# Graph attention layer over sorted edges with residual sum and layer norm

A Trainium2 kernel in Tile, and a series of changes to it. Each change is traced through the code, then its result is given.

A first phase computes key and value rows of all nodes into the DRAM table `kv_tab` and prepares receiver offsets while the pool `nodes` is open. The main part then walks 269 units of up to six 128-edge tiles: GpSimd gathers `kv` rows eight units ahead, TensorE computes the edge MLP and the queries at edges, ScalarE applies Silu, and VectorE forms scores and messages. Messages are summed per group of 16 tiles by one-hot matmuls, joined to a running total, added to `x`, normalized and written by SP. Tile's tracking orders accesses and slot releases, with manual dependencies between PSUM bank users, and the loop stands inside `tc.manual_schedule()`. A check of the receiver ranges selects a general fallback after the loop.

## The inputs

The reference program's inputs, by name, type and shape:

~~~text
x: float32 [6250, 128]
src: int32 [206250]
dst: int32 [206250]
edge_attr_32: float32 [206250, 32]
edge_attr_32_n2: float32 [206250, 32]
edge_weight: float32 [206250]
L0_gnn_rad_W1: float32 [32, 128]
L0_gnn_rad_b1: float32 [128]
L0_gnn_rad_W2: float32 [128, 128]
L0_gnn_rad_b2: float32 [128]
L0_gnn_sph_W1: float32 [32, 128]
L0_gnn_sph_b1: float32 [128]
L0_gnn_sph_W2: float32 [128, 128]
L0_gnn_sph_b2: float32 [128]
L0_gnn_Wq: float32 [128, 128]
L0_gnn_Wk: float32 [128, 128]
L0_gnn_Wv: float32 [128, 128]
~~~

## The kernel

This version passes the check below.

~~~python
import math
from contextlib import ExitStack
import numpy as np
import concourse.bass as bass
import concourse.tile as tile
from concourse import mybir
from concourse.bass import ds
from concourse.masks import make_identity
from concourse._compat import with_exitstack
F32 = mybir.dt.float32
BF16 = mybir.dt.bfloat16
U8 = mybir.dt.uint8
I32 = mybir.dt.int32
AF = mybir.ActivationFunctionType
OP = mybir.AluOpType
AX = mybir.AxisListType
PSUM = bass.MemoryType.PSUM
DRAM = bass.MemoryType.DRAM
SP = mybir.EngineType.SP
WAIT = mybir.DependencyInfo(mybir.DependencyClass.Sync, mybir.DependencyReason.DATA)
P = 128
N = 6250
D = 128
HEADS = 8
HD = D // HEADS
R = 32
E = 206250
GT = 16
QT = 4
NQ = GT // QT
NG = math.ceil(E / (P * GT))
NT = NG * GT
EG = P * GT
EQ = P * QT
QUADS = math.ceil(E / EQ)
NB = math.ceil(N / P)
NBC = 7
ROWS = (NB + 1) * P
W = 32
LB = 4
U = 6
XU = 6
MSGS = 7
RING = 10
CHECK = 20
XL = 3
NEIGHBORS = 16.0
EPS = 1e-5
SCALE = 1.0 / (math.sqrt(HD) * NEIGHBORS)
@with_exitstack
def gnn_kernel(ctx, tc, x, src, dst, weight, edges, rad_W1, rad_b1, rad_W2, rad_b2,
               sph_W1, sph_b1, sph_W2, sph_b2, Wq, Wk, Wv, out):
    nc = tc.nc
    const = ctx.enter_context(tc.tile_pool(name="const", bufs=1))
    dram = ctx.enter_context(tc.tile_pool(name="dram", bufs=1, space=DRAM))
    kv_tab = dram.tile([NB * P, 2 * D], F32, name="kv_tab")
    rel_lin = dram.tile([NT, P], BF16, name="rel_lin")
    acc = dram.tile([ROWS, D], F32, name="acc")
    wkv = const.tile([P, 2 * D], F32, name="wkv")
    wq = const.tile([P, D], F32, name="wq")
    dst_i = const.tile([P, NT], I32, name="dst_i")
    src_i = const.tile([P, NT], I32, name="src_i")
    src_x = const.tile([P, math.ceil(XU * U / GT) * GT], I32, name="src_x")
    scale = const.tile([P, NT], F32, name="scale")
    w1 = const.tile([P, D], F32, name="w1")
    w2 = const.tile([P, 2, D], F32, name="w2")
    b1 = const.tile([P, 2], F32, name="b1")
    b2 = const.tile([P, 2], F32, name="b2")
    bsum = const.tile([P, 1], F32, name="bsum")
    brow = const.tile([3, QT, D], BF16, name="brow")
    onesb = const.tile([3, P], BF16, name="onesb")
    ident = const.tile([P, P], F32, name="ident")
    col = const.tile([P, P], F32, name="col")
    row = const.tile([P, 1], F32, name="row")
    roww = const.tile([P, 1], F32, name="roww")
    ones = const.tile([P, P], F32, name="ones")
    eps = const.tile([P, 1], F32, name="eps")
    rel = const.tile([P, NT], F32, name="rel")
    gb_i = const.tile([1, NG], I32, name="gb_i")
    off = const.tile([P, NG, NQ], F32, name="off")
    rowq = const.tile([P, NG], F32, name="rowq")
    rowp = const.tile([P, NG], F32, name="rowp")
    gb = const.tile([P, NG], F32, name="gb")
    step = const.tile([P, NG - 1], F32, name="step")
    ends = const.tile([P, 8], F32, name="ends")
    general = const.tile([1, 1], I32, name="general")
    gp = ctx.enter_context(tc.tile_pool(name="group", bufs=2))
    ep = ctx.enter_context(tc.tile_pool(name="edge", bufs=2))
    aux = ctx.enter_context(tc.tile_pool(name="aux", bufs=1, space=PSUM))
    side = aux.tile([P, QT * P], F32, name="side")
    colp, rowwp = side[:, :P], side[:, P:P + 1]
    alphas = side[:, 2 * P:2 * P + U * HEADS].rearrange("p (t h) -> p t h", h=HEADS)
    def unit_of(name, bufs, width=D):
        return ep.tile([P, U, width], F32, name=name, bufs=bufs)
    def gather(o, table, index):
        return nc.gpsimd.indirect_dma_start(
            out=o, out_offset=None, in_=table,
            in_offset=bass.IndirectOffsetOnAxis(ap=index, axis=0))
    turn_of_quads = ((0, 0), (0, 1), (0, 2), (1, 0), (0, 3), (1, 2), (1, 1), (2, 0), (1, 3), (2, 1), (2, 2), (2, 3))
    order = [(b + g) * NQ + j for b in range(0, NG, 3) for g, j in turn_of_quads if (b + g) * NQ + j < QUADS]
    order[-7:] = [*range((NG - 2) * NQ, (NG - 1) * NQ), QUADS - 1, QUADS - 3, QUADS - 2]
    units = []
    for a, *rest in (order[i:i + 3] for i in range(0, len(order), 3)):
        units.append([a * QT + t for t in range(QT)])
        if rest:
            b, c = rest
            units[-1] += [b * QT, b * QT + 1]
            units.append([c * QT + t for t in range(QT)] + [b * QT + 2, b * QT + 3])
    UNITS = len(units)
    layers = [[(unit[0] // QT, 0), (unit[0] // QT, 1)] for unit in units]
    for v in range(1, UNITS, 2):
        b = units[v][-1] // QT
        layers[max(v - 2, 0)].append((b, 0))
        layers[v - 1].append((b, 1))
    group_of = [[t // GT for t in unit] for unit in units]
    first = [min(v for v in range(UNITS) if g in group_of[v]) for g in range(NG)]
    last = [max(v for v in range(UNITS) if g in group_of[v]) for g in range(NG)]
    place_of = {t: (v, k) for v, unit in enumerate(units) for k, t in enumerate(unit)}
    r_of = {}
    feats_of, relb_of, act_of, kv_of, hot_of, hotT_of, x_of, q_of, msg_of = ({} for _ in range(9))
    po_of, part_of, to_of, tot_of, xT_of, y0_of, kq_of, pick_of, pq_of, pw_of = ({} for _ in range(10))
    def tiles_in(ps, v):
        return ps.rearrange("p (t d) -> p t d", d=D)[:, :len(units[v])]
    def gathers(v, mark=None):
        kv = unit_of("kv", RING, 2 * D)
        for k, t in enumerate(units[v]):
            o = gather(kv[:, k, :], kv_tab, src_i[:, t:t + 1])
            if mark is not None and k == 0:
                tc.add_manual_dep(o.ins, mark.ins.name, WAIT, reason="no gather ahead of TensorE")
        kv_of[v] = kv
    def load_feats(g):
        feats_of[g] = gp.tile([P, EG // 2], F32, name="feats", bufs=3)
        nc.sync.dma_start(feats_of[g], edges[g])
    def quads_in(g):
        return min(NQ, QUADS - g * NQ)
    def load_rel(g):
        relb_of[g] = gp.tile([P, EQ], BF16, name="relb")
        r = rel_lin[g * GT:(g + 1) * GT, :].rearrange("(j t) e -> j (t e)", j=NQ)
        nc.sync.dma_start(relb_of[g], r[:, None, :].to_broadcast([NQ, W, EQ]))
    def pick(g):
        n = quads_in(g)
        pick_of[g] = gp.tile([P, NQ, W], F32, name="pick")
        nc.vector.tensor_tensor(
            pick_of[g][:, :n, :], colp[:, None, :W].to_broadcast([P, n, W]),
            off[:, g, :n, None].to_broadcast([P, n, W]), op=OP.is_equal)
    def turn_q(g, pt):
        n = quads_in(g)
        o = nc.tensor.matmul(pt[:, :n * W], x_of[g], pick_of[g][:, :n, :], start=True, stop=True)
        xT_of[g] = gp.tile([P, P], F32, name="xT")
        return o, lambda: nc.vector.tensor_copy(xT_of[g][:, :n * W], pt[:, :n * W])
    def make_q(g, pt):
        n = quads_in(g) * W
        o = nc.tensor.matmul(pt[:n, :D], xT_of[g][:, :n], wq, start=True, stop=True)
        q_of[g] = gp.tile([P, D], F32, name="q")
        return o, lambda: nc.vector.tensor_copy(q_of[g][:n, :], pt[:n, :D])
    def one_hots_T(g):
        hotT_of[g] = gp.tile([P, EQ], F32, name="hotT")
        nc.vector.tensor_tensor(hotT_of[g], relb_of[g], rowwp.to_broadcast([P, EQ]),
                                op=OP.is_equal)
    def rows_from(table, at):
        return table.bitcast(U8).rearrange("n b -> (n b)")[ds(at, P * D * 4)].rearrange(
            "(p b) -> p b", p=P)
    def load_x(g):
        r_of[g] = nc.values_load(gb_i[:1, g:g + 1], engines=(SP,), min_val=0, max_val=(N - P) * D * 4,
                                 skip_runtime_bounds_check_because="the table is clamped to it")
        x_of[g] = gp.tile([P, D], F32, name="x", bufs=XL + 4)
        nc.sync.dma_start(x_of[g].bitcast(U8), rows_from(x, r_of[g]))
    manual = ctx.enter_context(ExitStack())
    manual.enter_context(tc.manual_schedule())
    nc.sync.dma_start(src_x, src[:, :math.ceil(XU * U / GT) * GT])
    nc.scalar.dma_start(wkv[:, :D], Wk)
    nc.scalar.dma_start(wkv[:, D:], Wv)
    nc.scalar.dma_start(wq, Wq)
    make_identity(nc, ident)
    nc.gpsimd.iota(col, pattern=[[1, P]], base=0, channel_multiplier=0,
                   allow_small_or_imprecise_dtypes=True)
    nc.gpsimd.iota(row, pattern=[[1, 1]], base=0, channel_multiplier=1,
                   allow_small_or_imprecise_dtypes=True)
    nc.vector.memset(ones, 1.0)
    nc.vector.memset(eps, EPS)
    lit = const.tile([P, 1], F32, name="lit")
    nc.scalar.activation(lit, eps, AF.Silu)
    nc.vector.memset(ends, 0.0)
    nc.vector.memset(onesb, 1.0)
    with tc.tile_pool(name="nodes", bufs=1) as nodes, \
            tc.tile_pool(name="nodes_ps", bufs=2, space=PSUM) as nps:
        chunks = [(c, min(QT, NB - c)) for c in range(0, NB, QT)]
        xs_of = {}
        smalls = []
        for i, (w, b, bb) in enumerate(((rad_W2, rad_b1, rad_b2), (sph_W2, sph_b1, sph_b2))):
            smalls += [(w2[:, i, :], w), (b1[:, i:i + 1], b[:, None]), (b2[:, i:i + 1], bb[:, None])]
        for i, w in enumerate((rad_W1, sph_W1, rad_W1, sph_W1)):
            smalls.append((w1[i * R:(i + 1) * R, :], w))
        def load_nodes(k):
            c, n = chunks[k]
            xs = ep.tile([P, EQ], F32, name=("act", "act_b")[k % 2], bufs=4).rearrange("p (t d) -> p t d", d=D)
            xs_of[k, "nodes"] = xs
            full = min(n, N // P - c)
            if full > 0:
                nc.sync.dma_start(xs[:, :full, :],
                                  x[c * P:(c + full) * P, :].rearrange("(p n) d -> p n d", p=P))
            if full < n:
                nc.vector.memset(xs[:, full, :], 0.0)
                nc.sync.dma_start(xs[:N - (c + full) * P, full, :], x[(c + full) * P:, :])
        def gather_x(v):
            xs_of[v, "x"] = xs = unit_of("msg", MSGS)
            for k, t in enumerate(units[v]):
                gather(xs[:, k, :], x, src_x[:, t:t + 1])
        def turn(k, a, n):
            pt = nps.tile([P, QT, P], F32, name="pt", bufs=3)
            for i in range(n):
                nc.tensor.transpose(pt[:, i, :], xs_of[k][:, a + i, :], ident)
            xT_of[k, a] = nodes.tile([P, QT, P], F32, name="xT", bufs=4)
            nc.scalar.activation(xT_of[k, a][:, :n, :], pt[:, :n, :], AF.Copy)
        def k_and_v(k, a, n):
            if a == 0:
                kv_of[k] = unit_of("kv", RING, 2 * D)
            for h in range(0, n, 2):
                m = min(2, n - h)
                pk = nps.tile([P, 2, 2 * D], F32, name="pk", bufs=3)
                for i in range(m):
                    nc.tensor.matmul(pk[:, i, :], xT_of[k, a][:, h + i, :], wkv, start=True, stop=True)
                nc.vector.tensor_copy(kv_of[k][:, a + h:a + h + m, :], pk[:, :m, :])
            return kv_of[k]
        def store(k, kvs):
            c, n = chunks[k]
            nc.sync.dma_start(kv_tab[c * P:(c + n) * P, :].rearrange("(p n) d -> p n d", p=P),
                              kvs[:, :n, :])
        weights = nodes.tile([P, NT], F32, name="weights")
        qb = nodes.tile([P, NG, NQ], F32, name="qb")
        relT = nodes.tile([P, math.ceil(NT / P), P], BF16, name="relT")
        df = nodes.tile([1, NG * NQ], F32, name="df")
        b_in = nodes.tile([3, 2, D], F32, name="b_in")
        b_left = nodes.tile([3, D], F32, name="b_left")
        b_part = nodes.tile([3, D], BF16, name="b_part")
        b_all = nodes.tile([3, D], F32, name="b_all")
        b_row = nodes.tile([3, 3], F32, name="b_row")
        for i, b in enumerate((rad_b2, sph_b2)):
            smalls.append((b_in[:, i, :], b[None, :].to_broadcast([3, D])))
        def bias_rows():
            nc.vector.tensor_tensor(b_left, b_in[:, 0, :], b_in[:, 1, :], op=OP.add)
            for i in range(3):
                nc.vector.tensor_copy(b_part, b_left)
                nc.vector.tensor_scalar(b_row[:, i:i + 1], row[:3], float(i), None, op0=OP.is_equal)
                if i == 0:
                    nc.vector.tensor_scalar(b_all, b_part, b_row[:, 0:1], None, op0=OP.mult)
                else:
                    nc.vector.scalar_tensor_tensor(b_all, b_part, b_row[:, i:i + 1], b_all,
                                                   op0=OP.mult, op1=OP.add)
                if i < 2:
                    nc.vector.tensor_tensor(b_left, b_left, b_part, op=OP.subtract)
            nc.vector.tensor_copy(brow, b_all[:, None, :].to_broadcast([3, QT, D]))
        def firsts():
            nc.vector.tensor_copy(df, dst_i[:1, ::QT])
        def starts():
            pq = nps.tile([P, NG * NQ], F32, name="pb", bufs=1)
            nc.tensor.matmul(pq, ones[:1, :], df, start=True, stop=True)
            nc.vector.tensor_scalar(qb.rearrange("p g j -> p (g j)"), pq, float(N - W), 0.0,
                                    op0=OP.min, op1=OP.max)
        def receivers(part):
            g = slice(part * NG // 4, (part + 1) * NG // 4)
            t = slice(g.start * GT, g.stop * GT)
            relv = rel[:, t].rearrange("p (g j t) -> p g j t", j=NQ, t=QT)
            nc.vector.tensor_copy(rel[:, t], dst_i[:, t])
            nc.vector.tensor_tensor(
                relv, relv, qb[:, g, :, None].to_broadcast([P, g.stop - g.start, NQ, QT]),
                op=OP.subtract)
        def tables():
            nc.vector.tensor_scalar(gb, qb[:, :, 0], float(N - P), None, op0=OP.min)
            nc.vector.tensor_scalar(gb_i, gb[:1], float(D * 4), None, op0=OP.mult)
            load_x(0)
            for j in range(NQ):
                b = slice(j * W, (j + 1) * W)
                nc.vector.tensor_scalar(roww[b, :], row[b, :], float(j * W), None, op0=OP.subtract)
                nc.vector.tensor_tensor(rowq[b], qb[b, :, j], gb[b], op=OP.subtract)
            nc.vector.tensor_scalar(rowq, rowq, roww, None, op0=OP.add)
            nc.vector.tensor_tensor(off, gb[:, :, None].to_broadcast([P, NG, NQ]), qb, op=OP.subtract)
            nc.vector.tensor_scalar(off, off, row, None, op0=OP.add)
            nc.vector.tensor_copy(rowwp, roww)
            nc.vector.tensor_copy(colp, col)
        def steps():
            nc.vector.tensor_tensor(step, gb[:, 1:], gb[:, :NG - 1], op=OP.subtract)
            nc.vector.tensor_scalar(rowp[:, 1:], step, -1.0, row, op0=OP.mult, op1=OP.add)
            nc.vector.memset(rowp[:, :1], -1.0)
        def turn_rel(t):
            n = min(P, NT - t)
            pt = nps.tile([P, QT, P], F32, name="pt", bufs=3)
            nc.tensor.transpose(pt[:n, 0, :], rel[:, t:t + n], ident)
            nc.scalar.activation(relT[:n, t // P, :], pt[:n, 0, :], AF.Copy)
        def store_rel(a, b):
            for i, n in ((slice(a, min(b, NT // P)), P), (slice(NT // P, b), NT % P)):
                if i.start < i.stop:
                    t = slice(i.start * P, i.start * P + (i.stop - i.start) * n)
                    nc.sync.dma_start(rel_lin[t, :].rearrange("(n p) e -> p n e", p=n), relT[:n, i, :])
        def first_rel():
            turn_rel(0)
            store_rel(0, 1)
        AHEAD = RING - 2
        beside = {3: [firsts], 4: [starts], 5: [lambda: receivers(0)], 6: [tables],
                  7: [first_rel], 11: [steps]}
        q0 = []
        def first_q(f):
            q0.append(nps.tile([P, NG * NQ], F32, name="pb", bufs=1)[:, :D])
            f(0, q0[-1])[1]()
        n = len(chunks)
        beside.update({n + 1: [lambda: pick(0)], n + 2: [lambda: first_q(turn_q)],
                       n + 3: [lambda: one_hots_T(0)], n + 4: [lambda: first_q(make_q)], n + 5: [bias_rows]})
        for part in range(1, 4):
            beside.setdefault(7 + part, []).append(lambda part=part: receivers(part))
        for v in range(XU):
            gather_x(v)
        warm = nps.tile([P, NG * NQ], F32, name="pb", bufs=1)
        for _ in range(12):
            nc.tensor.transpose(warm[:, :P], ident, ident)
        for k in range(8):
            load_nodes(k)
            if k == 5:
                nc.sync.dma_start(dst_i, dst)
        work = [((k, "nodes"), 0, n) for k, (c, n) in enumerate(chunks)]
        for v in range(XU):
            work += [((v, "x"), a, min(QT, U - a)) for a in range(0, U, QT)]
        turn(*work[0])
        turn(*work[1])
        for i, (k, a, n) in enumerate(work):
            if i + 2 < len(work):
                turn(*work[i + 2])
            kvs = k_and_v(k, a, n)
            for o, w in smalls[i:i + 1]:
                nc.scalar.dma_start(o, w)
            if i >= len(chunks):
                kv_of[k[0]] = kvs
                t = (i - len(chunks) + 1) * P
                if t < NT:
                    turn_rel(t)
                for f in beside.get(i, []):
                    f()
                continue
            store(i, kvs)
            if i + 8 < len(chunks):
                load_nodes(i + 8)
            if i == 4:
                nc.sync.dma_start(src_i, src)
            for f in beside.get(i, []):
                f()
            if i == len(chunks) - 1:
                load_rel(0)
                load_feats(0)
                nc.sync.dma_start(weights, weight)
        for v in range(XU, AHEAD):
            gathers(v)
        nc.vector.tensor_tensor(bsum, b2[:, 0:1], b2[:, 1:2], op=OP.add)
        store_rel(1, math.ceil(NT / P))
        full = UNITS // 8 * 8
        for v in list(range(8)) + list(range(full, UNITS)):
            for k in range(0, len(units[v]), QT):
                m = min(QT, len(units[v]) - k)
                i, t = v * U + k, units[v][k]
                o, w = scale[:, i:i + m], weights[:, t:t + m]
                if v < 8:
                    o, w = (a[:, :full * U].rearrange("p (c t) -> p c t", t=8 * U)[:, :, b:b + m]
                            for a, b in ((scale, i), (weights, t)))
                nc.vector.tensor_scalar(o, w, SCALE, None, op0=OP.mult)
    with tc.tile_pool(name="ps", bufs=1, space=PSUM) as pp:
        def one_hots(g):
            hot_of[g] = gp.tile([P, GT, W], F32, name="hot", bufs=3)
            nc.vector.tensor_tensor(
                hot_of[g], rel[:, g * GT:(g + 1) * GT, None].to_broadcast([P, GT, W]),
                colp[:, None, :W].to_broadcast([P, GT, W]), op=OP.is_equal)
        readers = {}
        def after(o, mark, reason):
            tc.add_manual_dep(o.ins, mark.ins.name, WAIT, reason=reason)
        def behind(o, *banks):
            for bank in banks:
                if bank in readers:
                    after(o, readers.pop(bank), "a bank has one user at a time")
        def hidden_of(ph, k, q, i):
            g, j = divmod(q, NQ)
            r, c = 2 * R * (j // 2) + i * R, EQ * (j % 2)
            o = nc.tensor.matmul(ph[:, k, :], w1[r:r + R, :], feats_of[g][r:r + R, c:c + EQ],
                                 start=True, stop=True)
            behind(o, "ph%d" % k)
        def q_at_edges(v, part):
            for k in part:
                t = units[v][k]
                g, j = divmod(t // QT, NQ)
                b = slice(j * W, (j + 1) * W)
                o = nc.tensor.matmul(tiles_in(pq_of[v], v)[:, k], hotT_of[g][b, t % QT * P:(t % QT + 1) * P],
                                     q_of[g][b, :], start=True, stop=True)
                behind(o, "pq%d" % (k // QT))
        def hidden(s, v=None):
            ph = pp.tile([P, 3, EQ], F32, name="ph", bufs=1)
            for k, (q, i) in enumerate(layers[s][:3]):
                if v is not None and k == 2:
                    q_at_edges(v, range(QT))
                hidden_of(ph, k, q, i)
            if v is not None:
                q_at_edges(v, range(len(layers[s][:3]) // 3 * QT, len(units[v])))
            return ph
        def silu(ps, k, q, i):
            act = ep.tile([P, EQ], F32, name="act" if k < 2 else "act_b", bufs=4)
            readers["ph%d" % k] = nc.scalar.activation(act, ps[:, k, :], AF.Silu, bias=b1[:, i:i + 1])
            act_of[q, i] = act
        def silus(s, ph):
            for k, (q, i) in enumerate(layers[s][:3]):
                silu(ph, k, q, i)
        def weigh(v):
            n = len(units[v])
            for k in range(0, n, QT):
                m = min(QT, n - k) * D
                o = nc.tensor.matmul(pw_of[v][:, k * D:k * D + m], onesb,
                                     brow.rearrange("p t d -> p (t d)")[:, :m], start=True, stop=False)
                behind(o, "pw%d" % (k // QT))
            for k, t in enumerate(units[v]):
                for i in range(2):
                    o = nc.tensor.matmul(tiles_in(pw_of[v], v)[:, k],
                                         act_of[t // QT, i][:, t % QT * P:(t % QT + 1) * P], w2[:, i, :],
                                         start=False, stop=(i == 1 and k in (QT - 1, n - 1)))
            return o
        def multiply(v):
            kq_of[v] = unit_of("kq", 2)
            n = len(units[v])
            o = nc.vector.tensor_tensor(kq_of[v][:, :n], tiles_in(pq_of[v], v), kv_of[v][:, :n, :D],
                                        op=OP.mult)
            readers["pq0"] = readers["pq1"] = o
        def weigh_scores(v):
            m = kq_of[v][:, :len(units[v])]
            o = nc.vector.tensor_tensor(m, tiles_in(pw_of[v], v), m, op=OP.mult)
            readers["pw0"] = readers["pw1"] = o
        def scores(v):
            n = len(units[v])
            alpha = alphas[:, :n, :]
            nc.vector.tensor_reduce(alpha, kq_of[v][:, :n].rearrange("p t (h e) -> p t h e", e=HD),
                                    AX.X, OP.add)
            nc.vector.tensor_tensor(alpha, alpha,
                                    scale[:, v * U:v * U + n, None].to_broadcast([P, n, HEADS]), op=OP.mult)
            return alpha
        def messages(v, alpha):
            n = len(units[v])
            msg_of[v] = unit_of("msg", MSGS)
            nc.vector.tensor_tensor(
                msg_of[v][:, :n].rearrange("p t (h e) -> p t h e", e=HD),
                kv_of[v][:, :n, D:].rearrange("p t (h e) -> p t h e", e=HD),
                alpha[:, :, :, None].to_broadcast([P, n, HEADS, HD]), op=OP.mult)
        def message(t):
            v, k = place_of[t]
            return msg_of[v][:, k, :]
        def sum_quads(g, po, bank):
            for t in range(QT):
                for j in range(NQ):
                    o = nc.tensor.matmul(po[j * W:(j + 1) * W, :], hot_of[g][:, j * QT + t, :],
                                         message(g * GT + j * QT + t), start=(t == 0), stop=(t == QT - 1))
                    behind(o, bank)
            return o
        def wide_one_hots(q):
            t = slice(q * QT, (q + 1) * QT)
            d = gp.tile([P, QT], F32, name="d", bufs=NQ)
            nc.vector.tensor_copy(d, dst_i[:, t])
            nc.vector.tensor_scalar(d, d, gb[:, q // NQ:q // NQ + 1], None, op0=OP.subtract)
            hot_of[q, "wide"] = ep.tile([P, EQ], F32, name="wide", bufs=3).rearrange(
                "p (t r) -> p t r", r=P)
            nc.vector.tensor_tensor(hot_of[q, "wide"], d[:, :, None].to_broadcast([P, QT, P]),
                                    colp[:, None, :].to_broadcast([P, QT, P]), op=OP.is_equal)
        def sum_wide(po, t, start=False, stop=False):
            q = t // QT
            return nc.tensor.matmul(po, hot_of[q, "wide"][:, t % QT, :], message(t),
                                    start=start, stop=stop)
        def place(g):
            to = to_of[g] = gp.tile([P, 2, P], F32, name="to" if g < NG - 1 else "to_end",
                                    bufs=2 if g < NG - 1 else 1)
            if g < NG - 1:
                nc.vector.tensor_scalar(to[:, 0, :], colp, rowq[:, g:g + 1], None, op0=OP.is_equal)
            nc.vector.tensor_scalar(to[:, 1, :], colp, rowp[:, g:g + 1], None, op0=OP.is_equal)
        def part_sums(g, po):
            n = quads_in(g) * W
            part_of[g] = gp.tile([P, D], F32, name="part")
            return nc.vector.tensor_copy(part_of[g][:n, :], po[:n, :])
        def sum_group(g, ph, bank):
            n, part, to = quads_in(g) * W, part_of[g], to_of[g]
            o = nc.tensor.matmul(ph, to[:n, 0, :], part[:n, :], start=True, stop=(g == 0))
            behind(o, bank)
            if g:
                nc.tensor.matmul(ph, to[:, 1, :], tot_of[g - 1], start=False, stop=True)
            tot_of[g] = gp.tile([P, D], F32, name="tot")
        def totals(g, ph):
            nc.vector.tensor_copy(tot_of[g], ph)
            return add_x(g, ph)
        def first_of(g):
            return max(g - (g - (NG - LB)) % LB, 0)
        def add_x(g, total):
            start = first_of(g)
            if g == start:
                y0_of[g] = (gp.tile([P, LB, D], F32, name="y0"), gp.tile([P, LB, 2], F32, name="mv"))
            return nc.vector.tensor_tensor(y0_of[start][0][:, g - start, :], total, x_of[g], op=OP.add)
        def moments(g):
            y0, mv = y0_of[first_of(g)]
            k = g - first_of(g)
            st = gp.tile([P, 6], F32, name="st")
            nc.vector.bn_stats(st, y0[:, k, :])
            nc.vector.bn_aggr(mv[:, k, :], st)
        def roots(a, b):
            start = first_of(a)
            sd = gp.tile([P, LB], F32, name="sd")
            nc.scalar.activation(sd[:, :b - a], y0_of[start][1][:, a - start:b - start, 1], AF.Sqrt,
                                 bias=eps)
            return sd
        def shifts(a, b, sd):
            start, n = first_of(a), b - a
            rs = gp.tile([P, LB], F32, name="rs")
            nc.vector.reciprocal(rs[:, :n], sd[:, :n])
            shift = gp.tile([P, LB], F32, name="shift")
            nc.vector.scalar_tensor_tensor(shift[:, :n], y0_of[start][1][:, a - start:b - start, 0], -1.0,
                                           rs[:, :n], op0=OP.mult, op1=OP.mult)
            return rs, shift
        def apply(a, b, rs, shift):
            for g in range(a, b):
                y = y0_of[first_of(g)][0][:, g - first_of(g), :]
                nc.scalar.activation(y, y, AF.Identity, scale=rs[:, g - a:g - a + 1],
                                     bias=shift[:, g - a:g - a + 1])
                written.append((g, y))
        def normalize(a, b, sd):
            apply(a, b, *shifts(a, b, sd))
        def statistics(g):
            moments(g)
            if g < NG - LB and first_of(g + 1) > g:
                a, b, v, made = first_of(g), g + 1, last[g] + 3, []
                beside.setdefault(v + 1, []).append(lambda: made.append(roots(a, b)))
                at(v + 1, lambda: made.append(shifts(a, b, made[0])))
                beside.setdefault(v + 2, []).append(lambda: apply(a, b, *made[1]))
        def write_rows(n=1):
            for _ in range(min(n, len(written))):
                g, y = written.pop(0)
                nc.sync.dma_start(rows_from(out, r_of.pop(g)), y.bitcast(U8))
        def outside(o, values, low, high):
            lo = gp.tile([values.shape[0], 2], F32, name="lo", bufs=2)
            nc.vector.tensor_reduce(lo[:, 0:1], values, AX.X, OP.min)
            nc.vector.tensor_reduce(lo[:, 1:2], values, AX.X, OP.max)
            nc.vector.tensor_scalar(lo[:, 0:1], lo[:, 0:1], float(low), None, op0=OP.is_lt)
            nc.vector.scalar_tensor_tensor(o, lo[:, 1:2], float(high), lo[:, 0:1],
                                           op0=OP.is_gt, op1=OP.add)
        checks = [lambda: outside(ends[:, 0:1], rel, 0, W - 1),
                  lambda: outside(ends[:, 1:2], rowq, 0, P - 1),
                  lambda: outside(ends[:, 2:3], step, 0, P),
                  lambda: outside(ends[:, 3:4], gb[:, :1], 0, 0),
                  lambda: outside(ends[:, 4:5], gb[:, NG - 1:], N - P, N - P)]
        def verdict(ps):
            pe = ps[:1, U * D:U * D + 8]
            o = nc.tensor.matmul(pe, ones[:, :1], ends, start=True, stop=True)
            behind(o, "pw1")
            def read():
                found = gp.tile([1, 1], F32, name="found")
                o = nc.vector.tensor_reduce(found, pe, AX.X, OP.add)
                nc.vector.tensor_scalar(general, found, 0.0, None, op0=OP.is_gt)
                return o
            return read
        written = []
        G = NG - 1
        tasks, beside = {}, {}
        def at(v, f):
            tasks.setdefault(v, []).append(f)
        turns = {first[g] - 2: g for g in range(1, NG)}
        makes = {first[g] - 1: g for g in range(1, NG)}
        last_slot = [max(s for s in range(UNITS) for q, _ in layers[s] if q // NQ == g) for g in range(NG)]
        sums = {last[g] + 2: g for g in range(G - 1)}
        closes = {last[g] + 3: g for g in range(G - 1)}
        for g in range(NG):
            if first[g] - 4 >= 0:
                at(first[g] - 4, lambda g=g: pick(g))
            if g < G:
                at(first[g] + 2, lambda g=g: one_hots(g))
                at(last[g] + 1 if g < G - 1 else last[g], lambda g=g: place(g))
            if g < G - 1:
                at(last[g] + 3, lambda g=g: statistics(g))
            if g >= XL:
                at(first[g] - 8, lambda g=g: load_x(g))
                at(last_slot[g - 3], lambda g=g: load_feats(g))
            if g >= 2:
                at(max(first[g - 2] - 1, 0), lambda g=g: load_rel(g))
        for i, f in enumerate(checks):
            at(first[CHECK] + 2 * i, f)
        judged = next(v for v in range(first[CHECK] + 2 * len(checks) + 1, UNITS)
                      if v not in sums and v not in closes)
        for i in range(3):
            at(first[G - 2] + i, lambda q=G * NQ + (0, 2, 1)[i]: wide_one_hots(q))
        at(first[G - 1], lambda: place(G))
        pick(1)
        ph = hidden(0)
        for g in range(1, 3):
            load_feats(g)
            load_x(g)
        load_rel(1)
        silus(0, ph)
        for q, i in layers[0][3:]:
            hidden_of(ph, 2, q, i)
            silu(ph, 2, q, i)
        mark = None
        for v in range(UNITS - 2):
            pq_of[v] = pp.tile([P, 2 * EQ], F32, name="pq", bufs=1)
            after_q, after_w = [], []
            for k, (at_v, f) in enumerate(((turns, turn_q), (makes, make_q))):
                if v in at_v:
                    o, copy = f(at_v[v], pq_of[v][:, (U + k) * D:(U + k + 1) * D])
                    behind(o, "pq1")
                    after_q.append(copy)
            ph = hidden(v + 1, v)
            pw_of[v] = pp.tile([P, 2 * EQ], F32, name="pw", bufs=1)
            small = [pw_of[v][:, (U + k) * D:(U + k + 1) * D] for k in range(2)]
            if v in sums:
                g = sums[v]
                sum_quads(g, small[0], "pw1")
                after_w.append(lambda g=g: part_sums(g, small[0]))
            if v in closes:
                g = closes[v]
                sum_group(g, small[1], "pw1")
                after_w.append(lambda g=g: totals(g, small[1]))
            if v == judged:
                after_w.append(verdict(pw_of[v]))
            past, mark = mark, weigh(v)
            silus(v + 1, ph)
            for f in beside.get(v, []):
                f()
            if v + AHEAD < UNITS:
                gathers(v + AHEAD, past)
            multiply(v)
            for f in after_q:
                readers["pq1"] = f()
            if v in makes:
                one_hots_T(makes[v])
            weigh_scores(v)
            for f in after_w:
                readers["pw1"] = f()
            messages(v, scores(v))
            for f in tasks.get(v, []):
                f()
            write_rows()
            if v == first[G - 1]:
                n = nc.values_load(general, min_val=0, max_val=1)
        a, b = UNITS - 2, UNITS - 1
        pq_of[a] = pp.tile([P, 2 * EQ], F32, name="pq", bufs=1)
        ph = hidden(b, a)
        pw_of[a] = pp.tile([P, 2 * EQ], F32, name="pw", bufs=1)
        weigh(a)
        silus(b, ph)
        end = pp.tile([P, 3, EQ], F32, name="ph", bufs=1)
        sum_quads(G - 1, end[:, 0, :D], "ph0")
        wide = [t for unit in units for t in unit if t // GT == G]
        po = end[:, 2, :D]
        for t in wide:
            if place_of[t][0] < a:
                o = sum_wide(po, t, start=(t == wide[0]))
                behind(o, "ph2")
        multiply(a)
        part_sums(G - 1, end[:, 0, :D])
        pq_of[b] = pp.tile([P, 2 * EQ], F32, name="pq", bufs=1)
        q_at_edges(b, range(QT))
        sum_group(G - 1, end[:, 1, :D], "ph1")
        weigh_scores(a)
        pw_of[b] = pp.tile([P, 2 * EQ], F32, name="pw", bufs=1)
        weigh(b)
        sd = roots(G - 3, G - 1)
        normalize(G - 3, G - 1, sd)
        write_rows()
        messages(a, scores(a))
        totals(G - 1, end[:, 1, :D])
        moments(G - 1)
        for t in wide:
            if place_of[t][0] == a:
                sum_wide(po, t)
        nc.tensor.matmul(po, to_of[G][:, 1, :], tot_of[G - 1], start=False, stop=False)
        write_rows()
        sd = roots(G - 1, G)
        multiply(b)
        normalize(G - 1, G, sd)
        write_rows()
        weigh_scores(b)
        messages(b, scores(b))
        for t in units[b]:
            sum_wide(po, t, stop=(t == units[b][-1]))
        add_x(G, po)
        moments(G)
        sd = roots(G, G + 1)
        rs = gp.tile([P, LB], F32, name="rs")
        nc.vector.reciprocal(rs[:, 0:1], sd[:, 0:1])
        ys, mv = y0_of[first_of(G)]
        y = ys[:, LB - 1, :]
        nc.vector.tensor_scalar(y, y, mv[:, LB - 1, 0:1], rs[:, 0:1], op0=OP.subtract, op1=OP.mult)
        nc.sync.dma_start(out[N - P:, :], y)
    manual.close()
    def scatter_add(index, values):
        nc.gpsimd.indirect_dma_start(out=acc, out_offset=bass.IndirectOffsetOnAxis(ap=index, axis=0),
                                     in_=values, in_offset=None, compute_op=OP.add)
    def general_group(g):
        with tc.tile_pool(name="lg", bufs=1) as lg, tc.tile_pool(name="lb", bufs=1) as lb, \
                tc.tile_pool(name="lps", bufs=1, space=PSUM) as pp:
            feats = lg.tile([P, EG // 2], F32, name="feats_l")
            nc.sync.dma_start(feats, edges[ds(g, 1)].rearrange("o p e -> (o p) e"))
            cols = ds(g * GT, GT)
            src_g = lg.tile([P, GT], I32, name="src_g")
            nc.vector.tensor_copy(src_g, src_i[:, cols])
            dst_g = lg.tile([P, GT], I32, name="dst_g")
            nc.vector.tensor_copy(dst_g, dst_i[:, cols])
            dstf_g = lg.tile([P, GT], F32, name="dstf_g")
            nc.vector.tensor_copy(dstf_g, dst_g)
            scale_g = lg.tile([P, GT], F32, name="scale_g")
            nc.sync.dma_start(scale_g, weight[:, cols])
            nc.vector.tensor_scalar(scale_g, scale_g, SCALE, None, op0=OP.mult)
            for j in range(NQ):
                kv = lb.tile([P, QT, 2 * D], F32, name="kv_l")
                qe = lb.tile([P, QT, D], F32, name="qe_l")
                xe = lb.tile([P, QT, D], F32, name="xe_l")
                for t in range(j * QT, (j + 1) * QT):
                    gather(kv[:, t % QT, :], kv_tab, src_g[:, t:t + 1])
                    gather(xe[:, t % QT, :], x, dst_g[:, t:t + 1])
                px = pp.tile([P, QT, P], F32, name="px_l")
                for t in range(QT):
                    nc.tensor.transpose(px[:, t, :], xe[:, t, :], ident)
                nc.vector.tensor_copy(xe, px)
                pq = pp.tile([P, QT, D], F32, name="pq_l")
                for t in range(QT):
                    nc.tensor.matmul(pq[:, t, :], xe[:, t, :], wq, start=True, stop=True)
                nc.vector.tensor_copy(qe, pq)
                r0, c0 = 2 * R * (j // 2), EQ * (j % 2)
                act = lb.tile([P, 2, EQ], F32, name="act_l")
                for i in range(2):
                    ph = pp.tile([P, EQ], F32, name="ph_l")
                    r = slice(r0 + i * R, r0 + (i + 1) * R)
                    nc.tensor.matmul(ph, w1[r, :], feats[r, c0:c0 + EQ], start=True, stop=True)
                    nc.scalar.activation(act[:, i, :], ph, AF.Silu, bias=b1[:, i:i + 1])
                pt = pp.tile([P, EQ], F32, name="pt_l")
                for i in range(2):
                    nc.tensor.matmul(pt, w2[:, i, :], act[:, i, :], start=(i == 0), stop=(i == 1))
                wt = act[:, 0, :]
                nc.vector.tensor_scalar(wt, pt, bsum, None, op0=OP.add)
                pw = pp.tile([P, QT, D], F32, name="pw_l")
                for t in range(QT):
                    nc.tensor.transpose(pw[:, t, :], wt[:, t * P:(t + 1) * P], ident)
                m = qe
                nc.vector.tensor_tensor(m, qe, kv[:, :, :D], op=OP.mult)
                nc.vector.tensor_tensor(m, m, pw, op=OP.mult)
                alpha = lb.tile([P, QT, HEADS], F32, name="alpha_l")
                nc.vector.tensor_reduce(alpha, m.rearrange("p t (h e) -> p t h e", e=HD), AX.X, OP.add)
                nc.vector.tensor_tensor(
                    alpha, alpha,
                    scale_g[:, j * QT:(j + 1) * QT, None].to_broadcast([P, QT, HEADS]), op=OP.mult)
                msg = xe
                nc.vector.tensor_tensor(
                    msg.rearrange("p t (h e) -> p t h e", e=HD),
                    kv[:, :, D:].rearrange("p t (h e) -> p t h e", e=HD),
                    alpha[:, :, :, None].to_broadcast([P, QT, HEADS, HD]), op=OP.mult)
                for t in range(QT):
                    d = dstf_g[:, j * QT + t:j * QT + t + 1]
                    pd = pp.tile([P, P], F32, name="pd")
                    nc.tensor.transpose(pd, d.to_broadcast([P, P]), ident)
                    same = lb.tile([P, P], F32, name="same")
                    nc.vector.tensor_scalar(same, pd, d, None, op0=OP.is_equal)
                    earlier = lb.tile([P, P], F32, name="earlier")
                    nc.vector.tensor_tensor(earlier, same, before, op=OP.mult)
                    to = lb.tile([P, 4], F32, name="to")
                    nc.vector.tensor_reduce(to[:, 0:1], earlier, AX.X, OP.max)
                    nc.vector.tensor_tensor(to[:, 1:2], spare, d, op=OP.subtract)
                    nc.vector.tensor_tensor(to[:, 2:3], to[:, 1:2], to[:, 0:1], op=OP.mult)
                    to_i = lb.tile([P, 1], I32, name="to_i")
                    nc.vector.tensor_tensor(to_i, to[:, 2:3], d, op=OP.add)
                    ps = pp.tile([P, D], F32, name="ps_l")
                    nc.tensor.matmul(ps, same, msg[:, t, :], start=True, stop=True)
                    part = lb.tile([P, D], F32, name="part_l")
                    nc.scalar.activation(part, ps, AF.Copy)
                    scatter_add(to_i, part)
    def general_rows(r):
        with tc.tile_pool(name="ln", bufs=1) as lp:
            a = lp.tile([P, D], F32, name="a")
            nc.sync.dma_start(a, acc[ds(r, P), :])
            st = lp.tile([P, 6], F32, name="st_l")
            nc.vector.bn_stats(st, a)
            mv = lp.tile([P, 2], F32, name="mv_l")
            nc.vector.bn_aggr(mv, st)
            sd = lp.tile([P, 1], F32, name="sd_l")
            nc.scalar.activation(sd, mv[:, 1:2], AF.Sqrt, bias=eps)
            rs = lp.tile([P, 1], F32, name="rs_l")
            nc.vector.reciprocal(rs, sd)
            y = lp.tile([P, D], F32, name="y_l")
            nc.vector.tensor_scalar(y, a, mv[:, 0:1], rs, op0=OP.subtract, op1=OP.mult)
            nc.sync.dma_start(out[ds(r, P), :], y)
    with tc.If(n == 0, preferred_fallthrough_block=False) as held:
        pass
    with held.Else():
        before = const.tile([P, P], F32, name="before")
        nc.vector.tensor_scalar(before, col, row, None, op0=OP.is_lt)
        spare = const.tile([P, 1], F32, name="spare")
        nc.vector.tensor_scalar(spare, row, float(NB * P), None, op0=OP.add)
        nc.sync.dma_start(acc[:N, :], x)
        with tc.For_i(0, NG, 1) as g:
            general_group(g)
        with tc.For_i(0, N - P, P) as r:
            general_rows(r)
        general_rows(N - P)
_WEIGHTS = ["rad_W1", "rad_b1", "rad_W2", "rad_b2", "sph_W1", "sph_b1", "sph_W2", "sph_b2",
            "Wq", "Wk", "Wv"]
def _columns(v, mode):
    return np.pad(np.asarray(v), (0, NT * P - E), mode=mode).reshape(NT, P).T
def _features(*both):
    halves = [np.pad(np.asarray(v), ((0, NT * P - E), (0, 0))).reshape(NG, 2, EG // 2, R)
              for v in both]
    return np.stack(halves, axis=2).transpose(0, 1, 2, 4, 3).reshape(NG, P, EG // 2)
def kernel(**inputs):
    import concourse.bacc as bacc
    from concourse.bass_utils import run_bass_kernel_spmd
    given = {
        "x": inputs["x"],
        "src": _columns(inputs["src"], "edge"),
        "dst": _columns(inputs["dst"], "edge"),
        "weight": _columns(inputs["edge_weight"], "constant"),
        "edges": _features(inputs["edge_attr_32"], inputs["edge_attr_32_n2"]),
        **{w: inputs["L0_gnn_" + w] for w in _WEIGHTS},
    }
    nc = bacc.Bacc("TRN2", target_bir_lowering=False, num_devices=1)
    arrays, args = {}, []
    for name, v in given.items():
        v = np.ascontiguousarray(v)
        arrays[f"in_{name}"] = v
        args.append(nc.dram_tensor(f"in_{name}", v.shape, mybir.dt.from_np(v.dtype),
                                   kind="ExternalInput").ap())
    out = nc.dram_tensor("out_0", (N, D), F32, kind="ExternalOutput").ap()
    with tile.TileContext(nc) as tc:
        gnn_kernel(tc, *args, out)
    return run_bass_kernel_spmd(nc, [arrays], core_ids=[0]).results[0]["out_0"]
~~~

## The check

Each version is built for the chip and then run in the instruction-level simulator with its race detector on. The run must end, and the outputs must be finite and agree with the reference within bounds. A version can fail by a data race (a PSUM bank conflict among them), a semaphore race, a deadlock, NaN or inf, wrong values, a read of memory that it has not written, or a refusal by the build. The simulator fills memory that was never written with NaN and refuses most reads of bytes that still belong to an earlier tile. Tile gives a tile its slot at its first write; tiles of one tag take their slots in the order in which the code first writes them, while other ready work may be reordered; a deadlock over slots is found when the kernel is built.

## Change 1, to the kernel above

~~~diff
--- before.py
+++ after.py
@@ -42,6 +42,11 @@
 XU = 6
 MSGS = 7
 RING = 10
+ROW_BYTES = 2 * D * 4
+ROW_TILES = 26
+ROW_FIRST = 14
+ROW_LEAD = 5
+ROW_UNIT = 32
 CHECK = 20
 XL = 3
 NEIGHBORS = 16.0
@@ -61,6 +66,7 @@
     dst_i = const.tile([P, NT], I32, name="dst_i")
     src_i = const.tile([P, NT], I32, name="src_i")
     src_x = const.tile([P, math.ceil(XU * U / GT) * GT], I32, name="src_x")
+    at_i = const.tile([ROW_TILES, P], I32, name="at_i")
     scale = const.tile([P, NT], F32, name="scale")
     w1 = const.tile([P, D], F32, name="w1")
     w2 = const.tile([P, 2, D], F32, name="w2")
@@ -116,18 +122,41 @@
     first = [min(v for v in range(UNITS) if g in group_of[v]) for g in range(NG)]
     last = [max(v for v in range(UNITS) if g in group_of[v]) for g in range(NG)]
     place_of = {t: (v, k) for v, unit in enumerate(units) for k, t in enumerate(unit)}
-    r_of = {}
+    row_at = [ROW_FIRST + (n + 1) * (first[NG - 3] - 1 - ROW_FIRST) // ROW_TILES for n in range(ROW_TILES)]
+    r_of, row_of = {}, {}
     feats_of, relb_of, act_of, kv_of, hot_of, hotT_of, x_of, q_of, msg_of = ({} for _ in range(9))
     po_of, part_of, to_of, tot_of, xT_of, y0_of, kq_of, pick_of, pq_of, pw_of = ({} for _ in range(10))
     def tiles_in(ps, v):
         return ps.rearrange("p (t d) -> p t d", d=D)[:, :len(units[v])]
     def gathers(v, mark=None):
         kv = unit_of("kv", RING, 2 * D)
-        for k, t in enumerate(units[v]):
+        for k, t in enumerate(units[v][:U - 1] if v in row_at else units[v]):
             o = gather(kv[:, k, :], kv_tab, src_i[:, t:t + 1])
             if mark is not None and k == 0:
                 tc.add_manual_dep(o.ins, mark.ins.name, WAIT, reason="no gather ahead of TensorE")
         kv_of[v] = kv
+    def load_rows(v):
+        n = next((n for n in range(ROW_TILES) if v <= row_at[n] - ROW_LEAD), None)
+        start = (row_at[n - 1] if n else ROW_FIRST) - ROW_LEAD + 1 if n is not None else UNITS
+        if v < start:
+            return
+        slots, pieces = row_at[n] - ROW_LEAD + 1 - start, P // ROW_UNIT
+        a, b = ((j * pieces + slots - 1) // slots for j in (v - start, v - start + 1))
+        if v == start:
+            row_of[row_at[n]] = ep.tile([P, EQ], F32, name="wide", bufs=3)[:, None, :2 * D]
+        table = kv_tab.bitcast(U8).rearrange("(o n) b -> o (n b)", o=1)
+        for e in range(a * ROW_UNIT, min(b, pieces) * ROW_UNIT, ROW_UNIT):
+            _, rows = nc.values_load_multi_w_load_instructions(
+                at_i[n:n + 1, e:e + ROW_UNIT], engines=(SP,), min_val=0,
+                max_val=(N - 1) * ROW_BYTES, skip_runtime_bounds_check_because="senders are nodes")
+            for p in range(ROW_UNIT):
+                nc.sync.dma_start(row_of[row_at[n]][e + p:e + p + 1, 0, :].bitcast(U8),
+                                  table[:, ds(rows[p], ROW_BYTES)])
+    def kv_parts(v):
+        n = len(units[v])
+        if v not in row_at:
+            return [(slice(0, n), kv_of[v][:, :n])]
+        return [(slice(0, n - 1), kv_of[v][:, :n - 1]), (slice(n - 1, n), row_of[v])]
     def load_feats(g):
         feats_of[g] = gp.tile([P, EG // 2], F32, name="feats", bufs=3)
         nc.sync.dma_start(feats_of[g], edges[g])
@@ -229,7 +258,7 @@
         weights = nodes.tile([P, NT], F32, name="weights")
         qb = nodes.tile([P, NG, NQ], F32, name="qb")
         relT = nodes.tile([P, math.ceil(NT / P), P], BF16, name="relT")
-        df = nodes.tile([1, NG * NQ], F32, name="df")
+        df = scale[:1, :NG * NQ]
         b_in = nodes.tile([3, 2, D], F32, name="b_in")
         b_left = nodes.tile([3, D], F32, name="b_left")
         b_part = nodes.tile([3, D], BF16, name="b_part")
@@ -348,6 +377,14 @@
                 nc.sync.dma_start(weights, weight)
         for v in range(XU, AHEAD):
             gathers(v)
+        rows_f = nodes.tile([P, ROW_TILES], F32, name="rows_f")
+        for k, v in enumerate(row_at):
+            c = units[v][-1]
+            nc.vector.tensor_scalar(rows_f[:, k:k + 1], src_i[:, c:c + 1],
+                                    float(ROW_BYTES), None, op0=OP.mult)
+        pt = nps.tile([P, QT, P], F32, name="pt", bufs=3)
+        nc.tensor.transpose(pt[:ROW_TILES, 0, :], rows_f, ident)
+        nc.vector.tensor_copy(at_i, pt[:ROW_TILES, 0, :])
         nc.vector.tensor_tensor(bsum, b2[:, 0:1], b2[:, 1:2], op=OP.add)
         store_rel(1, math.ceil(NT / P))
         full = UNITS // 8 * 8
@@ -419,8 +456,9 @@
         def multiply(v):
             kq_of[v] = unit_of("kq", 2)
             n = len(units[v])
-            o = nc.vector.tensor_tensor(kq_of[v][:, :n], tiles_in(pq_of[v], v), kv_of[v][:, :n, :D],
-                                        op=OP.mult)
+            for u, kv in kv_parts(v):
+                o = nc.vector.tensor_tensor(kq_of[v][:, u], tiles_in(pq_of[v], v)[:, u], kv[:, :, :D],
+                                            op=OP.mult)
             readers["pq0"] = readers["pq1"] = o
         def weigh_scores(v):
             m = kq_of[v][:, :len(units[v])]
@@ -435,12 +473,12 @@
                                     scale[:, v * U:v * U + n, None].to_broadcast([P, n, HEADS]), op=OP.mult)
             return alpha
         def messages(v, alpha):
-            n = len(units[v])
             msg_of[v] = unit_of("msg", MSGS)
-            nc.vector.tensor_tensor(
-                msg_of[v][:, :n].rearrange("p t (h e) -> p t h e", e=HD),
-                kv_of[v][:, :n, D:].rearrange("p t (h e) -> p t h e", e=HD),
-                alpha[:, :, :, None].to_broadcast([P, n, HEADS, HD]), op=OP.mult)
+            for u, kv in kv_parts(v):
+                nc.vector.tensor_tensor(
+                    msg_of[v][:, u].rearrange("p t (h e) -> p t h e", e=HD),
+                    kv[:, :, D:].rearrange("p t (h e) -> p t h e", e=HD),
+                    alpha[:, u, :, None].to_broadcast([P, u.stop - u.start, HEADS, HD]), op=OP.mult)
         def message(t):
             v, k = place_of[t]
             return msg_of[v][:, k, :]
@@ -632,6 +670,7 @@
             for f in tasks.get(v, []):
                 f()
             write_rows()
+            load_rows(v)
             if v == first[G - 1]:
                 n = nc.values_load(general, min_val=0, max_val=1)
         a, b = UNITS - 2, UNITS - 1
~~~

For 26 units, the last tile of keys and values is now loaded by SP as single-row copies into a `wide` slot instead of a gather, and `df` becomes a view of `scale`. Two things are to be checked: whether `wide` always has a free slot when `load_rows` or `wide_one_hots` first writes a tile, and whether all 128 partitions of `row_of[v]` are loaded before `multiply(v)` reads them.

`row_at` runs from 23 to 259 in steps of 9 or 10. With `ROW_LEAD` 5, row tile n is first written at the end of unit `row_at[n - 1] - 4` and last read by `messages` in unit `row_at[n]`. Tile n + 1 overlaps it from `row_at[n] - 4`; tile n + 2 starts at `row_at[n + 1] - 4`, five or more units after `row_at[n]`. Two of the three `wide` slots are the most that row tiles hold. `wide_one_hots` runs in units 260, 261 and 262, behind the last row tile's read in 259, so its three tiles have three slots.

`slots` is 9 or 10 and `pieces` is 4. Each `b` is the next unit's `a`, from 0 up to 4, so each piece is issued once, the fourth in unit `row_at[n] - 7`. A piece is 32 DMAs of 1,024 bytes, one partition each: 128 partitions. `multiply(v)` comes seven units later and Tile makes it wait for them. Offsets up to 6,249 × 1,024 stay below 2^24, exact in float32. `df` is read in `starts` before the scaling loop overwrites `scale`.

Verdict: it passes the check.

Result: the version passed the check.

## Change 2, on top of change 1

~~~diff
--- before.py
+++ after.py
@@ -143,7 +143,7 @@
         slots, pieces = row_at[n] - ROW_LEAD + 1 - start, P // ROW_UNIT
         a, b = ((j * pieces + slots - 1) // slots for j in (v - start, v - start + 1))
         if v == start:
-            row_of[row_at[n]] = ep.tile([P, EQ], F32, name="wide", bufs=3)[:, None, :2 * D]
+            row_of[row_at[n]] = ep.tile([P, 1, 2 * D], F32, name="rows", bufs=2)
         table = kv_tab.bitcast(U8).rearrange("(o n) b -> o (n b)", o=1)
         for e in range(a * ROW_UNIT, min(b, pieces) * ROW_UNIT, ROW_UNIT):
             _, rows = nc.values_load_multi_w_load_instructions(
~~~

The row tiles of `load_rows` leave the tag `wide` and get a tag of their own, `rows`, with two slots of half the size. Two things are to be checked: whether the `edge` pool with the added `rows` slots fits in SBUF beside the pools open with it, and whether each `rows` tile has had its last read in `messages` by the time its slot is needed again.

Per partition, with tiles padded to 32 bytes, `const` takes 36,992 bytes and `group` 41,024. In `edge`, `kv` takes 10 × 6,144, `msg` 7 × 3,072, `kq` 2 × 3,072, `act` and `act_b` 4 × 2,048 each, and `wide` keeps 3 × 2,048 for `wide_one_hots`: 111,616. The tag `rows` adds 2 × 1,024, giving 113,664. The Trainium skill's page "SBUF — State Buffer" leaves 208 KiB, 212,992 bytes, so at most 21,312 remain beside these three pools.

`nodes` opens while all three are open. It needs `xT` 4 × 2,048, `weights` 6,464, `qb` 1,632, `relT` 3,328, the five bias tiles 2,336 and `rows_f` 128: 22,080 bytes. That is at least 768 more than remains, so the pool cannot be placed.

The slots of `rows` would hold. Tile n is last read in unit `row_at[n]`, and tile n + 2 is first written at `row_at[n + 1] - 4`, with steps of 9 or 10, so two tiles are live at most. The build stops earlier, at `nodes`.

Verdict: the build refuses it.

Result: the version was refused by the build.

~~~text
ValueError: Not enough space for pool "nodes" with 21.5625 kb per partition, max_allocated=0 in MemoryType.SB. There was 20.65625 kb per partition left
  Pool allocated at kernel.py:214
  line 863, in kernel: gnn_kernel(tc, *args, out)
~~~

## Change 3, on top of change 1

~~~diff
--- before.py
+++ after.py
@@ -605,7 +605,7 @@
                 at(first[g] - 4, lambda g=g: pick(g))
             if g < G:
                 at(first[g] + 2, lambda g=g: one_hots(g))
-                at(last[g] + 1 if g < G - 1 else last[g], lambda g=g: place(g))
+                at(min(last[g] + 2, UNITS - 3), lambda g=g: place(g))
             if g < G - 1:
                 at(last[g] + 3, lambda g=g: statistics(g))
             if g >= XL:
@@ -620,7 +620,8 @@
         for i in range(3):
             at(first[G - 2] + i, lambda q=G * NQ + (0, 2, 1)[i]: wide_one_hots(q))
         at(first[G - 1], lambda: place(G))
-        pick(1)
+        for g in range(2):
+            pick(g)
         ph = hidden(0)
         for g in range(1, 3):
             load_feats(g)
@@ -630,6 +631,10 @@
         for q, i in layers[0][3:]:
             hidden_of(ph, 2, q, i)
             silu(ph, 2, q, i)
+        ps = pp.tile([P, 2 * EQ], F32, name="pq", bufs=1)
+        turn_q(0, ps)[1]()
+        one_hots_T(0)
+        readers["pq1"] = make_q(0, ps)[1]()
         mark = None
         for v in range(UNITS - 2):
             pq_of[v] = pp.tile([P, 2 * EQ], F32, name="pq", bufs=1)
~~~

The change builds group 0's `pick`, `xT`, `hotT` and `q` again before the main loop, with a `pq` tile for the matmuls, and moves `place(g)` to a later unit for g up to 98. Two things are to be checked: whether the `pq` tile `ps` is released before `pq_of[0]` is first written, and whether `place(g)` writes `to_of[g]` before `sum_group(g)` reads it for every group, `G - 1` included.

`ps` takes the single `pq` slot. `turn_q(0, ps)` writes it, VectorE copies it to `xT`, `make_q(0, ps)` overwrites the same 128 columns, and VectorE copies those to `q`, its last access, kept in `readers["pq1"]`. `pq_of[0]` is first written by `turn_q(1, ...)`, since `first[1] - 2` is 0. Its `behind(o, "pq1")` waits for that copy, as does the slot's release. The copy needs only work that stands before the loop. Group 0's earlier `pick`, `xT`, `hotT` and `q` have no accessor left, so group 1's tiles find a slot. Group 2's `q` and `hotT` are written in unit 3, behind `q_at_edges(3)`, group 0's last reader.

`place(g)` runs among the tasks ending unit `last[g] + 2`; `closes` puts `sum_group(g)` in `last[g] + 3`. For g = 99, `last` is 266 and the cap `UNITS - 3` is also 266, inside `range(267)`, while `sum_group(G - 1, ...)` follows the loop. Successive groups end at least two units apart, so each `to` tile is read before its slot is needed. `place(G)` uses the separate tag `to_end`.

Verdict: it passes the check.

Result: the version passed the check.

## Change 4, on top of change 1

~~~diff
--- before.py
+++ after.py
@@ -258,7 +258,7 @@
         weights = nodes.tile([P, NT], F32, name="weights")
         qb = nodes.tile([P, NG, NQ], F32, name="qb")
         relT = nodes.tile([P, math.ceil(NT / P), P], BF16, name="relT")
-        df = scale[:1, :NG * NQ]
+        df = nodes.tile([1, NG * NQ], F32, name="df")
         b_in = nodes.tile([3, 2, D], F32, name="b_in")
         b_left = nodes.tile([3, D], F32, name="b_left")
         b_part = nodes.tile([3, D], BF16, name="b_part")
~~~

The change gives `df` a tile of its own in the `nodes` pool again, in place of a view of the first row of `scale`. Two things are to be checked: whether the `nodes` pool, with both `df` and `rows_f`, fits in SBUF beside the `const`, `group` and `edge` pools, and whether `firsts` writes every element of `df` that the matmul in `starts` reads.

`df` holds 404 float32 values: 1,616 bytes, padded to 1,632, reserved on every partition although one is used. The other `nodes` tiles are `xT` 4 × 2,048, `weights` 6,464, `qb` 1,632, `relT` 3,328, the bias tiles 2,336 and `rows_f` 128, together 22,080. With `df` the pool needs 23,712 bytes.

Open beside it, `const` takes 36,992: four arrays of 6,464 (`dst_i`, `src_i`, `scale`, `rel`) and 11,136 for the rest, `at_i`, `before` and `spare` included. `group` takes 41,024, with `feats` 12,288, `hot` 6,144, `hotT` and `y0` 4,096 each, `x` 3,584 and 10,816 in small tags. `edge` takes 111,616, of which `kv` is 61,440. From about 208 KiB of usable space (224 KiB less 16 KiB of descriptor scratch) at most 23,360 bytes remain, at least 352 too few, so `nodes` cannot be placed.

The data itself is covered: `firsts` copies `dst_i[:1, ::QT]`, 1,616 / 4 = 404 elements, and the matmul in `starts` reads those 404. The pool is refused before any of it can run.

Verdict: the build refuses it.

Result: the version was refused by the build.

~~~text
ValueError: Not enough space for pool "nodes" with 23.15625 kb per partition, max_allocated=0 in MemoryType.SB. There was 22.65625 kb per partition left
  Pool allocated at kernel.py:214
  line 863, in kernel: gnn_kernel(tc, *args, out)
~~~

## Change 5, to the kernel above

~~~diff
--- before.py
+++ after.py
@@ -567,7 +567,7 @@
                 at(first[g] - 4, lambda g=g: pick(g))
             if g < G:
                 at(first[g] + 2, lambda g=g: one_hots(g))
-                at(last[g] + 1 if g < G - 1 else last[g], lambda g=g: place(g))
+                at(min(last[g] + 2, UNITS - 3), lambda g=g: place(g))
             if g < G - 1:
                 at(last[g] + 3, lambda g=g: statistics(g))
             if g >= XL:
@@ -582,7 +582,8 @@
         for i in range(3):
             at(first[G - 2] + i, lambda q=G * NQ + (0, 2, 1)[i]: wide_one_hots(q))
         at(first[G - 1], lambda: place(G))
-        pick(1)
+        for g in range(2):
+            pick(g)
         ph = hidden(0)
         for g in range(1, 3):
             load_feats(g)
~~~

The change makes group 0's `pick` tile a second time before the main loop and moves `place(g)` to unit `last[g] + 2`, capped at `UNITS - 3`. Two things are to be checked: whether the two `pick` slots come free for each later `pick` when group 0 takes one twice, and whether `to_of[g]` is written before `sum_group(g)` reads it for every group.

The tag `pick` has two slots. Group 0's first tile is read by `turn_q` in the `nodes` phase, at an earlier point of the code. The second `pick(0)` takes the other slot, and `pick(1)` takes the first one, whose reader lies behind it. The second tile of group 0 has no reader, so its own write is its only access. `pick(2)`, among the tasks of unit 0, finds its slot free. From there `pick(g)` runs in unit `first[g] - 4` and `turn_q(g)` in `first[g] - 2`. `pick(3)` in unit 4 follows the read of `pick(1)` in unit 0, and `pick(4)` in unit 6 follows that of `pick(2)` in unit 2. `off` and `colp`, which `pick` reads, are written in `tables`.

`place(g)` now stands at the end of unit `last[g] + 2`, and `sum_group(g)` in unit `last[g] + 3` for g up to 98. Group 99 ends in unit 266, equal to `UNITS - 3`, and the loop's `range(267)` reaches it; `sum_group(G - 1, ...)` comes after the loop. The ends of successive groups are at least two units apart, so the two `to` slots suffice.

Verdict: it passes the check.

Result: the version passed the check.

## Change 6, on top of change 3

~~~diff
--- before.py
+++ after.py
@@ -122,7 +122,7 @@
     first = [min(v for v in range(UNITS) if g in group_of[v]) for g in range(NG)]
     last = [max(v for v in range(UNITS) if g in group_of[v]) for g in range(NG)]
     place_of = {t: (v, k) for v, unit in enumerate(units) for k, t in enumerate(unit)}
-    row_at = [ROW_FIRST + (n + 1) * (first[NG - 3] - 1 - ROW_FIRST) // ROW_TILES for n in range(ROW_TILES)]
+    row_at = [ROW_FIRST + (n + 1) * (UNITS - 4 - ROW_FIRST) // ROW_TILES for n in range(ROW_TILES)]
     r_of, row_of = {}, {}
     feats_of, relb_of, act_of, kv_of, hot_of, hotT_of, x_of, q_of, msg_of = ({} for _ in range(9))
     po_of, part_of, to_of, tot_of, xT_of, y0_of, kq_of, pick_of, pq_of, pw_of = ({} for _ in range(10))
@@ -143,7 +143,7 @@
         slots, pieces = row_at[n] - ROW_LEAD + 1 - start, P // ROW_UNIT
         a, b = ((j * pieces + slots - 1) // slots for j in (v - start, v - start + 1))
         if v == start:
-            row_of[row_at[n]] = ep.tile([P, EQ], F32, name="wide", bufs=3)[:, None, :2 * D]
+            row_of[row_at[n]] = ep.tile([P, 1, 2 * D], F32, name="rows", bufs=2)
         table = kv_tab.bitcast(U8).rearrange("(o n) b -> o (n b)", o=1)
         for e in range(a * ROW_UNIT, min(b, pieces) * ROW_UNIT, ROW_UNIT):
             _, rows = nc.values_load_multi_w_load_instructions(
@@ -258,7 +258,7 @@
         weights = nodes.tile([P, NT], F32, name="weights")
         qb = nodes.tile([P, NG, NQ], F32, name="qb")
         relT = nodes.tile([P, math.ceil(NT / P), P], BF16, name="relT")
-        df = scale[:1, :NG * NQ]
+        df = nodes.tile([1, NG * NQ], F32, name="df")
         b_in = nodes.tile([3, 2, D], F32, name="b_in")
         b_left = nodes.tile([3, D], F32, name="b_left")
         b_part = nodes.tile([3, D], BF16, name="b_part")
~~~

The change spreads `row_at` up to unit `UNITS - 4`, gives the row tiles their own two-slot tag `rows`, and returns `df` to the `nodes` pool. Two things are to be checked: whether the `edge` and `nodes` pools with the added `rows` and `df` tiles fit in SBUF, and whether each `rows` slot is released by its readers before `load_rows` needs it for a later unit.

Tag `rows` asks for two slots of `[P, 1, 2 * D]` float32, 2 × 1,024 bytes, while `wide` keeps 3 × 2,048. `edge` grows from 111,616 to 113,664 bytes per partition. `const` takes 36,992 and `group` 41,024, so about 208 KiB of usable space (224 KiB less 16 KiB of descriptor scratch) leaves at most 21,312.

`nodes` opens beside them. `xT` 4 × 2,048, `weights` 6,464, `qb` 1,632, `relT` 3,328, the bias tiles 2,336 and `rows_f` 128 make 22,080; `df`, 404 float32 values padded to 1,632 bytes, makes 23,712. That is at least 2,400 more than remains. Each addition alone is already too much: 22,080 exceeds 21,312, and without `rows` 23,712 would exceed 23,360. The pool cannot be placed.

The `rows` slots would be released in time. `row_at` now ends at 265 with steps of 9 or 10. Tile n is last read in unit `row_at[n]`, and tile n + 2 is first written at `row_at[n + 1] - 4`, five or more units later, so two are live at most.

Verdict: the build refuses it.

Result: the version was refused by the build.

~~~text
ValueError: Not enough space for pool "nodes" with 23.15625 kb per partition, max_allocated=0 in MemoryType.SB. There was 20.65625 kb per partition left
  Pool allocated at kernel.py:214
  line 868, in kernel: gnn_kernel(tc, *args, out)
~~~

## Change 7, to the kernel above

~~~diff
--- before.py
+++ after.py
@@ -178,8 +178,6 @@
                    allow_small_or_imprecise_dtypes=True)
     nc.vector.memset(ones, 1.0)
     nc.vector.memset(eps, EPS)
-    lit = const.tile([P, 1], F32, name="lit")
-    nc.scalar.activation(lit, eps, AF.Silu)
     nc.vector.memset(ends, 0.0)
     nc.vector.memset(onesb, 1.0)
     with tc.tile_pool(name="nodes", bufs=1) as nodes, \
@@ -203,7 +201,7 @@
                 nc.vector.memset(xs[:, full, :], 0.0)
                 nc.sync.dma_start(xs[:N - (c + full) * P, full, :], x[(c + full) * P:, :])
         def gather_x(v):
-            xs_of[v, "x"] = xs = unit_of("msg", MSGS)
+            xs_of[v, "x"] = xs = unit_of("msg", XU)
             for k, t in enumerate(units[v]):
                 gather(xs[:, k, :], x, src_x[:, t:t + 1])
         def turn(k, a, n):
~~~

The change removes the early Silu activation with its tile `lit`, and lets `gather_x` ask for `msg` tiles with `XU` slots while `messages` still asks for `MSGS`. Two things are to be checked: whether the tag `msg` can be given two different `bufs` and still have a slot for every live tile, and whether no later instruction depends on `lit` or on the activation that writes it.

`unit_of` passes its `bufs` argument straight to `ep.tile([P, U, width], F32, name=name, bufs=bufs)`, and with no `tag=` the name is the tag. `gather_x` now asks for `msg` with `XU`, which is 6, six times in the first phase. `messages` asks for `msg` with `MSGS`, which is 7, in the same pool `edge`. All tiles of a tag share one set of `bufs` slots, so the tag's count must be a single number, and the pool already holds 6 for it.

The conflict is met while the code is traced: the first `messages(v, scores(v))` of the main loop, in unit 0, reaches `msg_of[v] = unit_of("msg", MSGS)` and asks for 7. The question of live tiles per slot never arises, because the build stops at this request.

The removal of `lit` is harmless. Only its own activation accessed the tile, and `eps`, its input, is still set by `nc.vector.memset(eps, EPS)`. The Trainium skill's page "ScalarE: Activation LUTs" says the compiler back end puts a table load before every activation that needs one, so later Silu calls still get their table.

Verdict: the build refuses it.

Result: the version was refused by the build.

~~~text
AssertionError: In a pool, same tags must have the same bufs, align_bytes and offset, but bufs 7 != 6 or align_bytes 32 != 32 or offset None != None for msg
  line 822, in kernel: gnn_kernel(tc, *args, out)
  line 629, in gnn_kernel: messages(v, scores(v))
  line 437, in messages: msg_of[v] = unit_of("msg", MSGS)
  line 94, in unit_of: return ep.tile([P, U, width], F32, name=name, bufs=bufs)
~~~
